# A change to a kernel

A Trainium2 kernel in raw Bass. Each change is traced through the code before it is run; then its result is given, and at the end why.

## The inputs

The reference program's inputs, by name, type and shape:

~~~text
x: float32 [2048, 512]
src: int32 [32768]
dst: int32 [32768]
edge_weight: float32 [32768]
L0_gnn_weight: float32 [512, 512]
L0_ffn_Wg: float32 [512, 8]
L0_ffn_bg: float32 [8]
L0_ffn_W1: float32 [8, 512, 64]
L0_ffn_b1: float32 [8, 64]
L0_ffn_W2: float32 [8, 64, 512]
L0_ffn_b2: float32 [8, 512]
~~~

## The kernel

This version passes the check below. Parts that the changes do not touch are left out, as marked.

~~~python
import concourse.bass as bass
from concourse import mybir
from contextlib import ExitStack
F32 = mybir.dt.float32
F16 = mybir.dt.float16
I32 = mybir.dt.int32
U32 = mybir.dt.uint32
ALU = mybir.AluOpType
ACT = mybir.ActivationFunctionType
AX = mybir.AxisListType
P = 128
N, D, E = 2048, 512, 32768
NE, FF = 8, 64
NB = N // P
KD = D // P
KF = NE * FF // P
T = E // P
RB = 4
PARTS = 2
CT = (T * 3 // 8, T * 5 // 8)
C0 = (0, CT[0])
GT = (7, 11)
GTM = max(GT)
CAP = tuple(g * P for g in GT)
Q = tuple(NB * g for g in GT)
Q0 = (0, Q[0])
QM = max(Q)
STEP = 8
STEPS = tuple(c // STEP for c in CT)
S0 = (0, STEPS[0])
TI = 4
SUB = tuple(tuple(min(TI, g - t) for t in range(0, g, TI)) for g in GT)
SUBS = tuple(len(n) for n in SUB)
SLOTS = 2 * GTM
SLOT0 = ((GTM - GT[0], GTM), (0, GTM))
OUTER = GTM - GT[0]
INNER = 2 * GT[0]
FOLDED = 2
assert FOLDED * TI == 2 * KD and all(n == TI for n in SUB[1][:FOLDED])
assert OUTER * 2 * D == 4 * STEP * P and 3 * NB * T + RB * T <= INNER * 2 * D
STACK = 96
SC_W = 4096.0
SC_X = 256.0
SC_M = 256.0
SC_H = 256.0
SC_C = 256.0
EPS = 1e-5
MAGIC = float(0x5F3759DF)
class Order:
    def __init__(self, eng, sem, alone):
        self.eng, self.sem, self.alone = eng, sem, alone
        self.done, self.k, self.i = 0, 0, None
    def loop(self, i, per, times):
        self.i, self.per, self.times, self.k = i, per, times, 0
    def end(self):
        assert self.k == self.per, f"{self.k} completions in a turn"
        self.done += self.per * self.times
        self.i, self.k = None, 0
    def mark(self, ins):
        ins.then_inc(self.sem, 1)
        if self.i is None:
            self.done += 1
            return self.done
        self.k += 1
        return self.i * self.per + (self.done + self.k)
    def __call__(self, ins, alone=False):
        value = self.mark(ins)
        if alone:
            self.alone(self.eng, self.sem, value)
        else:
            self.eng.wait_ge(self.sem, value)
def gnn_moe(nc, x, src, dst, w, wg, gate_w, gate_b, w1, b1, w2, b2, out, h_dram, cap=CAP):
    ctx = ExitStack()
    with ctx:
        def sb(name, shape, dt):
            return ctx.enter_context(nc.sbuf_tensor(name, shape, dt))
        def sem(name):
            return ctx.enter_context(nc.semaphore(name))
# ... lines 79 to 163 left out
        bank = [ctx.enter_context(nc.psum_tensor(f"bank{i}", [P, D], F32)) for i in range(8)]
        H_BANK, X_BANK = (0, 1), (6, 7)
        SUM_BANK = (0, 1)
        SORT_BANK = (2, 3, 4, 5)
# ... lines 168 to 200 left out
        def wait(eng, semaphore, value):
            if not isinstance(value, int) or value > 0:
                eng.wait_ge(semaphore, value)
        def wait_alone(eng, semaphore, value):
            if not isinstance(value, int):
                value = eng.snap(eng.to_reg(value))
                eng.wait_ge(consts_made, 1)
            eng.wait_ge(semaphore, value)
# ... lines 209 to 222 left out
        NODES = (0, ((2, STEPS[0] - 2),), NB)
        DOUBLE = (STEPS[1] - NB + 2)
        FIRST = (0, ((2, DOUBLE), (DOUBLE, NB - 4)), NB)
        SECOND = (0, ((6, NB - 2),), NB + 3)
        def h_at(t, at):
            if at < INNER:
                return rows[:, bass.ds(t + OUTER, 1), :].rearrange("p o d -> p (o d)")
            return result[:, t - INNER, :].bitcast(F16)
        @block.sync
        def _(sp):
# ... lines 233 to 252 left out
            def store_h(t, h, at):
                sp.wait_ge(h_split, t + 1)
                sp.dma_start(h_dram[bass.ds(t * P, P), :], h_at(t, at)).then_inc(h_stored, 16)
            sweep(sp, store_h, 0, ((0, INNER),), NB)
            def store(b, h, at):
                sp.wait_ge(result_made, b + 1)
                sp.dma_start(out[bass.ds(b * P, P), :], result[:, h, :]).then_inc(stored[h], 16)
# ... lines 260 to 264 left out
        def _(g):
# ... lines 266 to 293 left out
            def scaled(whole, hi):
                own(nc.gpsimd.tensor_scalar(whole, whole, SC_M, None, ALU.mult))
                own(nc.gpsimd.tensor_copy(hi, whole))
            def split(n, whole, hi, lo):
                scaled(whole, hi)
                nc.gpsimd.tensor_tensor(lo, whole, hi, ALU.subtract).then_inc(weights_split, 1)
                g.wait_ge(weights_split, n)
# ... lines 301 to 311 left out
            def gather(n, h, at):
                c = at // NB
                wait_alone(g, staged, n + 1)
                for j in range(GT[c]):
                    g.indirect_dma_start(rows[:, SLOT0[c][h] + j, :], None, h_dram[:, :],
                                         bass.IndirectOffsetOnAxis(ap=at_i[:, h, j:j + 1], axis=0))\
                     .then_inc(gathered[h][j // TI], 16)
# ... lines 319 to 321 left out
            with g.If(spill > 0):
                with g.Fori(0, T) as t:
                    g.wait_ge(sp_read, t * NB + 1)
                    nc.gpsimd.tensor_copy(spill_at[:, :], dst_i[:, bass.ds(t, 1)]).then_inc(sp_idx, 1)
                    wait_alone(g, sp_idx, t + 1)
                    g.indirect_dma_start(spill_rows[:, :], None, h_dram[:, :],
                                         bass.IndirectOffsetOnAxis(ap=spill_at[:, 0:1], axis=0)).then_inc(sp_got, 16)
            sweep(g, gather, NB, ((NB, 2 * NB),), 2 * NB)
        @block.scalar
        def _(a):
# ... lines 332 to 350 left out
            def rows_of(t, h):
                wait(a, xnT_moved, t - 1)
                nc.scalar.activation(xn[:, h, :], acc[:, bass.ds(t, 1), :].rearrange("p o d -> p (o d)"),
                                     ACT.Identity, bias=shift[:, bass.ds(t, 1)], scale=rstd[:, bass.ds(t, 1)])\
                  .then_inc(xn_made, 1)
            def transposed_hi(t, h):
                a.wait_ge(xnT_moved, t + 1)
                wait(a, h_summed, t - 1)
                nc.scalar.activation(xnT[:, h, 0, :, :].rearrange("p k n -> p (k n)"), bank[X_BANK[h]][:, :],
                                     ACT.Copy, scale=SC_X).then_inc(xnT_hi, 1)
            def places_low(c, s, h):
                a.wait_ge(plain_made, s + (S0[c] + 1))
                for j in range(STEP):
                    last = nc.scalar.activation(rows_oh[h][:, 3, j // TI, :, j % TI], plain_oh[:, h, j // TI, :, j % TI],
                                                ACT.Copy, scale=w_low[:, bass.ds(s * STEP + (C0[c] + j), 1)])
                last.then_inc(low_made, 1)
            def copy_part(c):
                a.wait_ge(part_sorted, c + 1)
                for f in range(4):
                    nc.scalar.activation(sorted_f[:, f, Q0[c]:Q0[c] + Q[c]], bank[SORT_BANK[f]][:, 0:Q[c]], ACT.Copy)\
                      .then_inc(part_copied, 1)
                a.wait_ge(part_copied, 4 * (c + 1))
            def stage(n, h, at):
                c = at // NB
                first = bass.ds(n * GT[c] + (Q0[c] - c * NB * GT[c]), GT[c])
                wait(a, sums_done, n - 1)
                nc.scalar.activation(at16[:, h, :, 0:GT[c]], sorted_f[:, 1:4, first], ACT.Copy)
                nc.scalar.activation(at_i[:, h, 0:GT[c]], sorted_f[:, 0, first], ACT.Copy).then_inc(staged, 1)
# ... lines 379 to 398 left out
            sweep(a, node, *NODES)
            def times_ratio(n, h, sub):
                pe_tiles = (n - (h + NB)) * (8 * TI) + (16 * TI + 8 * NB * SUB[0][sub])
                a.wait_ge(gathered[h][sub], pe_tiles)
                wait(a, folded, (n - NB) * FOLDED + (sub - 1))
                for t in range(TI):
                    last = nc.scalar.activation(ratio_rows[:, sub, t, :], rows[:, SLOT0[1][h] + sub * TI + t, 0:D],
                                                ACT.Copy, scale=ratio[:, bass.ds((n - NB) * GT[1] + (sub * TI + t), 1)])
                last.then_inc(ratio_rows_made, 1)
            def first_sweep(n, h, at):
                if at < DOUBLE:
                    places_low(1, n * 2 + 2, 0)
                    places_low(1, n * 2 + 3, 1)
                elif at < NB - 4:
                    places_low(1, n + (DOUBLE + 2), h)
                elif at == NB - 2:
                    copy_part(1)
                stage(n + 2, h, at + 2)
# ... lines 417 to 419 left out
            a.wait_ge(ratio_made, 1)
            for sub in range(FOLDED):
                times_ratio(NB, 0, sub)
            def second_sweep(p, h, at):
                b, d, bh = p - 1, p - 2, 1 - h
# ... lines 425 to 436 left out
                    a.wait_ge(shared_made, d + 1)
                    nc.scalar.activation(sharedT[:, h, 0, :, :].rearrange("p k n -> p (k n)"), shared[:, h, :],
                                         ACT.Copy).then_inc(shared_hi, 1)
                if at < NB - 2:
                    stage(p + (NB + 2), h, NB)
                if at < NB:
                    wait_alone(a, mean_known, p + 1)
                    nc.scalar.activation(xn[:, h, :], row, ACT.Square, bias=neg_mean[:, h:h + 1],
                                         accum_out=squares[:, h:h + 1]).then_inc(squares2_made, 1)
                if 1 <= at < NB + 1:
                    a.wait_ge(top_known, b + 1)
                    nc.scalar.activation(tanh_half[:, bh, :], lead[:, bh, :], ACT.Tanh, scale=0.5).then_inc(tanh_done, 1)
                if at < NB - 1:
                    times_ratio(p + (NB + 1), bh, 1)
                if at < NB:
                    wait_alone(a, shift_known, p + 1)
                    nc.scalar.activation(xn[:, h, :], row, ACT.Identity, bias=shift[:, h:h + 1],
                                         scale=rstd[:, h:h + 1]).then_inc(y_made, 1)
                if 1 <= at < NB + 1:
                    a.wait_ge(up_done, b + 1)
                    for k in range(KF):
                        last = nc.scalar.activation(hidden[:, bh, k * P:(k + 1) * P], bank[UP][:, k * P:(k + 1) * P],
                                                    ACT.Gelu, bias=b1_col[:, k:k + 1], scale=1.0 / (SC_X * SC_M))
                    last.then_inc(hidden_made, 1)
            sweep(a, second_sweep, *SECOND)
        @block.vector
        def _(v):
            own = Order(v, vec, wait_alone)
            def rsqrt_newton(y, xv, t):
                nc.vector.tensor_scalar(y.bitcast(I32), xv.bitcast(I32), -0.5, MAGIC, ALU.mult, ALU.add)
                own(nc.vector.tensor_scalar(xv, xv, -0.5, None, ALU.mult))
                for _ in range(3):
                    if y.shape[-1] == 1:
                        own(nc.vector.scalar_tensor_tensor(t, y, y, xv, ALU.mult, ALU.mult))
                    else:
                        own(nc.vector.tensor_tensor(t, y, y, ALU.mult))
                        own(nc.vector.tensor_tensor(t, t, xv, ALU.mult))
                    own(nc.vector.scalar_tensor_tensor(y, t, 1.5, y, ALU.add, ALU.mult))
            v.wait_ge(s_src, 16)
            own(nc.vector.tensor_scalar(block_i[:, :], src_i[:, :], 7, None, ALU.logical_shift_right))
            own(nc.vector.tensor_copy(block16[:, :], block_i[:, :]))
            v.wait_ge(consts_made, 1)
            for b in range(NB):
                last = nc.vector.tensor_scalar(onehot[:, b, :], block16[:, :], float(b), None, ALU.is_equal)
            own(last)
            for r in range(NB // RB):
                some = slice(r * RB, (r + 1) * RB)
                nc.vector.tensor_tensor_scan(counted[:, some, :].rearrange("p b c -> p (b c)"), keep,
                                             onehot[:, some, :].rearrange("p b c -> p (b c)"),
                                             0.0, ALU.mult, ALU.add).then_inc(onehot_made, 1)
            nc.vector.tensor_scalar(local_i[:, :], src_i[:, :], P - 1, None, ALU.bitwise_and)
            part = [slice(C0[c], C0[c] + CT[c]) for c in range(PARTS)]
            for c in range(PARTS):
                last = nc.vector.tensor_scalar(first_tile[:, part[c]], block16[:, part[c]], float(GT[c]), None, ALU.mult)
            own(last)
            v.wait_ge(s_edge, 32)
            nc.vector.tensor_copy(field[:, 1, :], local_i[:, :])
            nc.vector.tensor_copy(field[:, 0, :], dst_i[:, :])
            own(nc.vector.tensor_scalar(field[:, 2, :], w_in[:, :], SC_W, None, ALU.mult))
            own(nc.vector.scalar_tensor_tensor(field[:, 3, :], w_in[:, :], SC_W, field[:, 2, :],
                                               ALU.mult, ALU.subtract))
            nc.vector.tensor_copy(w_low[:, :], field[:, 3, :]).then_inc(w_low_made, 1)
            for r in range(NB // RB):
                v.wait_ge(counts_summed, r + 1)
                for q in range(2):
                    two = slice(r * RB + 2 * q, r * RB + 2 * q + 2)
                    last = nc.vector.scalar_tensor_tensor(
                        picked[:, two, :].rearrange("p b c -> p (b c)"), bank[2 * r + q][:, :], 2047.0,
                        onehot[:, two, :].rearrange("p b c -> p (b c)"), ALU.min, ALU.mult)
                last.then_inc(picked_made, 1)
            v.wait_ge(ranks_summed, 1)
            rank = bank[0][:, 0:T]
            for c in range(PARTS):
                nc.vector.tensor_scalar(unfit[:, part[c]], bank[0][:, part[c]], float(cap[c]), 0.0, ALU.is_ge, ALU.add,
                                        accum_out=unfit_sum[:, c:c + 1])
            own(nc.vector.tensor_copy(rank_i[:, :], rank))
            own(nc.vector.tensor_scalar(slot_i[:, 1, :], rank_i[:, :], 7, None, ALU.logical_shift_right))
            nc.vector.tensor_tensor(unfit16[:, :], unfit_sum[:, 0:1], unfit_sum[:, 1:2], ALU.add).then_inc(unfit_made, 1)
            own(nc.vector.tensor_scalar(slot_i[:, 0, :], rank_i[:, :], P - 1, None, ALU.bitwise_and))
            own(nc.vector.tensor_tensor(first_tile[:, :], first_tile[:, :], slot_i[:, 1, :], ALU.add))
            nc.vector.tensor_copy(slot[:, 0, :], slot_i[:, 0, :])
            own(nc.vector.scalar_tensor_tensor(slot[:, 1, :], unfit[:, :], 4096.0, first_tile[:, :],
                                               ALU.mult, ALU.add))
            v.wait_ge(s_x[3], 16)
            done = 3 * NB // 4
            for b in range(done, NB):
                last = nc.vector.bn_stats(stats[:, b - done, :], acc[:, b, :])
            own(last)
            for b in range(done, NB):
                last = nc.vector.bn_aggr(mv[:, b - done, :], stats[:, b - done, :])
            own(last)
            nc.vector.tensor_scalar(neg_mean[:, done:], mv[:, :, 0], -1.0, None, ALU.mult)
            nc.vector.tensor_scalar(var[:, done:], mv[:, :, 1], EPS, None, ALU.add)
            v.wait_ge(squares_made, 1)
            own(nc.vector.tensor_scalar(var[:, :done], squares[:, :done], 1.0 / D, EPS, ALU.mult, ALU.add))
            rsqrt_newton(rstd[:, :], var[:, :], newton[:, :])
            nc.vector.tensor_tensor(shift[:, :], neg_mean[:, :], rstd[:, :], ALU.mult).then_inc(rstd_made, 1)
            for k in range(KD):
                v.wait_ge(wgT_hi, k + 1)
                nc.vector.scalar_tensor_tensor(wgT[:, 1, k, :], bank[2 + k][:, :], SC_M, wgT[:, 0, k, :],
                                               ALU.mult, ALU.subtract).then_inc(wgT_split, 1)
            v.wait_ge(consts_made, 2)
            def transposed_low(t, h):
                v.wait_ge(xnT_hi, t + 1)
                nc.vector.scalar_tensor_tensor(xnT[:, h, 1, :, :].rearrange("p k n -> p (k n)"), bank[X_BANK[h]][:, :],
                                               SC_X, xnT[:, h, 0, :, :].rearrange("p k n -> p (k n)"),
                                               ALU.mult, ALU.subtract).then_inc(xnT_split, 1)
            def h_low(t, h, at):
                v.wait_ge(h_hi, t + 1)
                nc.vector.scalar_tensor_tensor(h_at(t, at)[:, D:2 * D], bank[H_BANK[h]][:, :], SC_H / (SC_X * SC_M),
                                               h_at(t, at)[:, 0:D], ALU.mult, ALU.subtract).then_inc(h_split, 1)
            def spread(tiles, groups, ti, width):
                return tiles.rearrange("p (g t) -> p g t", t=ti).unsqueeze(2).to_broadcast([P, groups, width, ti])
            def repeated(table, groups, width, ti):
                return table[:, 0:width, :].unsqueeze(1).to_broadcast([P, groups, width, ti])
            def places_plain(c, s, h):
                wait(v, places_used, s + (S0[c] - 1))
                G = STEP // TI
                at = bass.ds(s * STEP + C0[c], STEP)
                nc.vector.tensor_tensor(plain_oh[:, h], repeated(iota_t, G, P, TI), spread(slot[:, 0, at], G, TI, P),
                                        ALU.is_equal).then_inc(plain_made, 1)
            def places(c, s, h):
                G = STEP // TI
                at = bass.ds(s * STEP + C0[c], STEP)
                nc.vector.tensor_tensor(tile_oh[:, h, :, 0:Q[c], :], repeated(iota_t, G, Q[c], TI),
                                        spread(slot[:, 1, at], G, TI, Q[c]), ALU.is_equal)
                v.wait_ge(plain_made, s + (S0[c] + 1))
                for f in range(3):
                    last = nc.vector.tensor_tensor(rows_oh[h][:, f], plain_oh[:, h], spread(field[:, f, at], G, TI, P),
                                                   ALU.mult)
                last.then_inc(places_made, 1)
            def node(t, h, at):
                if at < STEPS[0] - 1:
                    places_plain(0, t + 1, 1 - h)
                if at < NB - 1:
                    transposed_low(t + 1, 1 - h)
                if at > 0:
                    h_low(t - 1, 1 - h, at - 1)
                if at < STEPS[0] - 1:
                    places(0, t + 1, 1 - h)
                elif at == NB - 2:
                    places_plain(1, 0, 0)
                elif at == NB - 1:
                    places(1, 0, 0)
            places_plain(0, 0, 0)
            transposed_low(0, 0)
            places(0, 0, 0)
            sweep(v, node, *NODES)
            h_low(NB - 1, 1, NB - 1)
            def select_plain(n, h, at):
                v.wait_ge(staged, n + 1)
                wait(v, wsel_made, n)
                G = SUBS[at // NB]
                nc.vector.tensor_tensor(plain_sel[:, 0:G, :, :], repeated(iota_t, G, P, TI),
                                        spread(at16[:, h, 0, 0:G * TI], G, TI, P), ALU.is_equal)\
                  .then_inc(sel_made, 1)
            def select(n, h, at, half):
                G = SUBS[at // NB]
                first = FOLDED * (half * (at // NB))
                v.wait_ge(sel_made, n + 1)
                nc.vector.tensor_tensor(wsel[:, h, half, first:G], plain_sel[:, first:G, :, :],
                                        spread(at16[:, h, 1 + half, first * TI:G * TI], G - first, TI, P),
                                        ALU.mult).then_inc((high_made, wsel_made)[half], 1)
            def select_all(n, h, at):
                select_plain(n, h, at)
                select(n, h, at, 0)
                select(n, h, at, 1)
            def fold(n, h, sub):
                v.wait_ge(ratio_rows_made, (n - NB) * FOLDED + (sub + 1))
                low = rows[:, SLOT0[1][h] + sub * TI:SLOT0[1][h] + (sub + 1) * TI, D:2 * D]
                nc.vector.tensor_tensor(low, low, ratio_rows[:, sub, :, :], ALU.add).then_inc(folded, 1)
            def add_messages(n, b, h):
                v.wait_ge(sums_done, n + 1)
                row = acc[:, bass.ds(b, 1), :].rearrange("p o d -> p (o d)")
                nc.vector.scalar_tensor_tensor(row, bank[SUM_BANK[h]][:, :], 1.0 / (SC_W * SC_H), row,
                                               ALU.mult, ALU.add).then_inc(sums_read, 1)
            def places_all(s, h):
                places_plain(1, s, h)
                places(1, s, h)
            places_all(1, 1)
            select_all(0, 0, 0)
            def first_sweep(n, h, at):
                if at == 0:
                    places_all(2, 0)
                select_all(n + 1, 1 - h, at + 1)
                if at == 0:
                    places_all(3, 1)
                elif at < DOUBLE:
                    places_all(n * 2 + 2, 0)
                    places_all(n * 2 + 3, 1)
                elif at < NB - 4:
                    places_all(n + (DOUBLE + 2), h)
                add_messages(n, n, h)
            sweep(v, first_sweep, *FIRST)
            v.wait_ge(sums_read, NB)
            v.wait_ge(part_copied, 4 * PARTS)
            own(nc.vector.tensor_scalar(ratio_den[:, :], sorted_f[:, 2, Q0[1]:], 0.0, None, ALU.is_equal))
            own(nc.vector.tensor_tensor(ratio_den[:, :], ratio_den[:, :], sorted_f[:, 2, Q0[1]:], ALU.add))
            own(nc.vector.reciprocal(ratio_den[:, :], ratio_den[:, :]))
            nc.vector.tensor_tensor(ratio[:, :], ratio_den[:, :], sorted_f[:, 3, Q0[1]:], ALU.mult).then_inc(ratio_made, 1)
            for sub in range(FOLDED):
                fold(NB, 0, sub)
            v.wait_ge(spill_known, 1)
            spill = v.value_load(spill_i[0:1, 0:1], min_val=0, max_val=E)
            with v.If(spill > 0):
                for half in range(2):
                    nc.vector.tensor_tensor(spill_w[:, half, :], field[:, 2 + half, :], unfit[:, :], ALU.mult)\
                      .then_inc((sp_read, sp_sel)[half], 1)
                with v.Fori(0, T) as t:
                    v.wait_ge(sp_sel, t * (2 * NB + 1) + 1)
                    nc.vector.tensor_copy(spill_src[:, :], src_i[:, bass.ds(t, 1)]).then_inc(sp_sel, 1)
                    with v.Fori(0, NB) as b:
                        turn = t * NB + b
                        v.wait_ge(sp_sel, turn * 2 + t + 2)
                        for half in range(2):
                            last = nc.vector.tensor_scalar(spill_sel[:, half, :], iota[:, :], spill_src[:, 0:1],
                                                           spill_w[:, half, bass.ds(t, 1)], ALU.is_equal, ALU.mult)
                        last.then_inc(sp_sel, 1)
                        v.wait_ge(sp_sel, turn * 2 + t + 3)
                        nc.vector.tensor_scalar(spill_src[:, :], spill_src[:, :], -float(P), None, ALU.add)\
                          .then_inc(sp_sel, 1)
                        v.wait_ge(sp_sum, turn + 1)
                        row = acc[:, bass.ds(b, 1), :].rearrange("p o d -> p (o d)")
                        nc.vector.scalar_tensor_tensor(row, bank[GATE][:, :], 1.0 / (SC_W * SC_H), row,
                                                       ALU.mult, ALU.add).then_inc(sp_read, 1)
                v.wait_ge(sp_read, T * NB + 1)
            def finish(p, bh, at):
                v.wait_ge(down_done, p - 2)
                if at >= 5:
                    v.wait_ge(stored[bh], (p - (3 + bh)) * 8)
                nc.vector.scalar_tensor_tensor(result[:, bh, :], bank[DOWN][:, :], 1.0 / (SC_C * SC_M),
                                               acc[:, bass.ds(p - 3, 1), :].rearrange("p o d -> p (o d)"),
                                               ALU.mult, ALU.add).then_inc(result_made, 1)
            def second_sweep(p, h, at):
                b, d, bh = p - 1, p - 2, 1 - h
                row = acc[:, bass.ds(p, 1), :].rearrange("p o d -> p (o d)") if at < NB else None
                if 3 <= at and at != NB + 1:
                    finish(p, bh, at)
                if at < NB - 1:
                    select_all(p + (NB + 1), bh, NB)
                if 2 <= at < NB + 2:
                    v.wait_ge(hidden_made, d + 1)
                    v.wait_ge(spread_done, d + 1)
                    nc.vector.tensor_tensor(shared[:, h, :], hidden[:, h, :], bank[SHARE][:, :], ALU.mult)\
                      .then_inc(shared_made, 1)
                if 1 <= at < NB + 1:
                    v.wait_ge(yT_hi, b + 1)
                    nc.vector.scalar_tensor_tensor(xnT[:, bh, 1, :, :].rearrange("p k n -> p (k n)"), bank[XT2][:, :],
                                                   SC_X, xnT[:, bh, 0, :, :].rearrange("p k n -> p (k n)"),
                                                   ALU.mult, ALU.subtract).then_inc(yT_split, 1)
                if at < NB - 1:
                    fold(p + (NB + 1), bh, 0)
                if at < NB:
                    v.wait_ge(sums_done, p + (NB + 1))
                    nc.vector.scalar_tensor_tensor(row, bank[SUM_BANK[h]][:, :], 1.0 / (SC_W * SC_H), row,
                                                   ALU.mult, ALU.add, accum_out=sums[:, h:h + 1]).then_inc(sums_read, 1)
                    v.wait_ge(sums_read, p + (NB + 1))
                    nc.vector.tensor_scalar(neg_mean[:, h:h + 1], sums[:, h:h + 1], -1.0 / D, None, ALU.mult)\
                      .then_inc(mean_known, 1)
                if 1 <= at < NB + 1:
                    v.wait_ge(gate_done, b + 1)
                    own(nc.vector.scalar_tensor_tensor(logits[:, bh, :], bank[GATE][:, 0:NE], 1.0 / (SC_X * SC_M),
                                                       gate_bias[:, :], ALU.mult, ALU.add), alone=True)
                    own(nc.vector.max(top[:, bh, :], logits[:, bh, :]))
                    nc.vector.tensor_tensor(lead[:, bh, :], top[:, bh, 0:1], top[:, bh, 1:2], ALU.subtract)\
                      .then_inc(top_known, 1)
                    own(nc.vector.max_index(top_at[:, bh, :], top[:, bh, :], logits[:, bh, :]))
                    nc.vector.tensor_copy(top_f[:, bh, :], top_at[:, bh, 0:2])
                if 2 <= at < NB + 2:
                    v.wait_ge(shared_hi, d + 1)
                    nc.vector.tensor_tensor(sharedT[:, h, 1, :, :].rearrange("p k n -> p (k n)"), shared[:, h, :],
                                            sharedT[:, h, 0, :, :].rearrange("p k n -> p (k n)"), ALU.subtract)\
                      .then_inc(shared_split, 1)
                if at == NB + 1:
                    finish(p, bh, at)
                if at < NB:
                    v.wait_ge(squares2_made, p + 1)
                    own(nc.vector.tensor_scalar(var[:, h:h + 1], squares[:, h:h + 1], 1.0 / D, EPS, ALU.mult, ALU.add))
                    rsqrt_newton(rstd[:, h:h + 1], var[:, h:h + 1], newton[:, h:h + 1])
                    nc.vector.tensor_tensor(shift[:, h:h + 1], neg_mean[:, h:h + 1], rstd[:, h:h + 1], ALU.mult)\
                      .then_inc(shift_known, 1)
                if 1 <= at < NB + 1:
                    v.wait_ge(tanh_done, b + 1)
                    nc.vector.tensor_scalar(top_share[:, bh, 0:1], tanh_half[:, bh, :], 0.5 * SC_C, 0.5 * SC_C,
                                            ALU.mult, ALU.add)
                    own(nc.vector.tensor_scalar(top_share[:, bh, 1:2], tanh_half[:, bh, :], -0.5 * SC_C, 0.5 * SC_C,
                                                ALU.mult, ALU.add))
                    nc.vector.tensor_scalar(share[:, bh, :], iota8[:, :], top_f[:, bh, 0:1], top_share[:, bh, 0:1],
                                            ALU.is_equal, ALU.mult)
                    own(nc.vector.tensor_scalar(second_share[:, bh, :], iota8[:, :], top_f[:, bh, 1:2],
                                                top_share[:, bh, 1:2], ALU.is_equal, ALU.mult))
                    own(nc.vector.tensor_tensor(share[:, bh, :], share[:, bh, :], second_share[:, bh, :], ALU.add))
                    own(nc.vector.tensor_copy(share16[:, bh, 0:2, 0:NE],
                                              share[:, bh, :].unsqueeze(1).to_broadcast([P, 2, NE])))
                    nc.vector.tensor_tensor(share16[:, bh, 2, 0:NE], share[:, bh, :], share16[:, bh, 0, 0:NE],
                                            ALU.subtract).then_inc(share_made, 1)
                if at < NB - 1:
                    fold(p + (NB + 1), bh, 1)
            sweep(v, second_sweep, *SECOND, order=own, per=2 * (3 + 8 + 4))
        @block.tensor
        def _(pe):
            def split_product(out_ap, pairs, more=()):
                terms = [t for (lh, ll), (rh, rl) in pairs for t in ((lh, rh), (lh, rl), (ll, rh))] + list(more)
                for n, (left, right) in enumerate(terms):
                    last = nc.tensor.matmul(out_ap, left, right, start=(n == 0), stop=(n == len(terms) - 1))
                return last
            pe.wait_ge(consts_made, 1)
            for r in range(NB // RB):
                pe.wait_ge(onehot_made, r + 1)
                for q in range(2):
                    two = slice(r * RB + 2 * q, r * RB + 2 * q + 2)
                    nc.tensor.matmul(bank[2 * r + q][:, :], ones[:, :],
                                     counted[:, two, :].rearrange("p b c -> p (b c)"), start=True, stop=False)
                    last = nc.tensor.matmul(bank[2 * r + q][:, :], tri[:, :],
                                            onehot[:, two, :].rearrange("p b c -> p (b c)"), start=False, stop=True)
                last.then_inc(counts_summed, 1)
            for r in range(NB // RB):
                pe.wait_ge(picked_made, r + 1)
                for b in range(r * RB, (r + 1) * RB):
                    last = nc.tensor.matmul(bank[0][:, 0:T], ident16[:, :], picked[:, b, :],
                                            start=(b == 0), stop=(b == NB - 1))
            last.then_inc(ranks_summed, 1)
            pe.wait_ge(s_wg, 16)
            for k in range(KD):
                for e in range(KD):
                    last = nc.tensor.transpose(bank[2 + k][:, e * P:(e + 1) * P], wg_in[:, e, k * P:(k + 1) * P],
                                               ident[:, :])
                last.then_inc(wgT_moved, 1)
            pe.wait_ge(unfit_made, 1)
            nc.tensor.matmul(bank[1][:, 0:1], ones[:, :], unfit16[:, :], start=True, stop=True)\
                .then_inc(unfit_summed, 1)
            def transpose_node(t, h):
                pe.wait_ge(xn_made, t + 1)
                wait(pe, xnT_split, t - 1)
                for k in range(KD):
                    last = nc.tensor.transpose(bank[X_BANK[h]][:, k * P:(k + 1) * P], xn[:, h, k * P:(k + 1) * P],
                                               ident[:, :])
                last.then_inc(xnT_moved, 1)
            def move(c, s, h, start=False, stop=False):
                pe.wait_ge(places_made, s + (S0[c] + 1))
                pe.wait_ge(low_made, s + (S0[c] + 1))
                for j in range(STEP):
                    for f in range(4):
                        last = nc.tensor.matmul(bank[SORT_BANK[f]][:, 0:Q[c]], rows_oh[h][:, f, j // TI, :, j % TI],
                                                tile_oh[:, h, j // TI, 0:Q[c], j % TI],
                                                start=start and j == 0, stop=stop and j == STEP - 1)
                last.then_inc(places_used, 1)
                if stop:
                    pe.wait_ge(xnT_split, NB if c else STEPS[0])
                    nc.tensor.matmul(bank[7][:, 0:P], ones[:, :], ones[:, :], start=True, stop=True)\
                        .then_inc(part_sorted, 1)
            def node(t, h, at):
                if at < NB - 1:
                    transpose_node(t + 1, 1 - h)
                pe.wait_ge(xnT_split, t + 1)
                wait(pe, h_split, t - 1)
                split_product(bank[H_BANK[h]][:, :],
                              [((xnT[:, h, 0, k, :], xnT[:, h, 1, k, :]), (wgT[:, 0, k, :], wgT[:, 1, k, :]))
                               for k in range(KD)]).then_inc(h_summed, 1)
                if at < STEPS[0]:
                    move(0, t, h, start=at == 0, stop=at == STEPS[0] - 1)
            transpose_node(0, 0)
            pe.wait_ge(wgT_split, KD)
            sweep(pe, node, *NODES)
            def messages(n, h, at, sub):
                c = at // NB
                if sub == 0:
                    pe.wait_ge(wsel_made, n + 1)
                    wait(pe, sums_read, n - 1)
                before = 8 * NB * (SUB[0][sub] if sub < SUBS[0] else 0) if c else 0
                tiles = SUB[c][sub]
                pe.wait_ge(gathered[h][sub], (n - (h + c * NB)) * (8 * tiles) + (16 * tiles + before))
                products = ((0, 0), (0, 1), (1, 0))
                if c and sub < FOLDED:
                    products = products[:2]
                    pe.wait_ge(folded, (n - NB) * FOLDED + (sub + 1))
                for t in range(tiles):
                    for half, cols in products:
                        last = nc.tensor.matmul(bank[SUM_BANK[h]][:, :], wsel[:, h, half, sub, :, t],
                                                rows[:, SLOT0[c][h] + sub * TI + t, cols * D:(cols + 1) * D],
                                                start=(sub == 0 and t == 0 and half == 0 and cols == 0),
                                                stop=(sub == SUBS[c] - 1 and t == tiles - 1 and half == 1))
                if sub == SUBS[c] - 1:
                    last.then_inc(sums_done, 1)
            pe.wait_ge(part_copied, 4)
            def first_sweep(n, h, at):
                if at == 0:
                    move(1, 0, 0, start=True)
                    move(1, 1, 1)
                    move(1, 2, 0)
                    pe.wait_ge(h_split, NB)
                    messages(n, h, at, 0)
                    messages(n, h, at, 1)
                elif at == 1:
                    messages(n, h, at, 0)
                    move(1, 3, 1)
                    messages(n, h, at, 1)
                elif at < DOUBLE:
                    move(1, n * 2, 0)
                    messages(n, h, at, 0)
                    move(1, n * 2 + 1, 1)
                    messages(n, h, at, 1)
                else:
                    messages(n, h, at, 0)
                    if at < NB - 2:
                        move(1, n + DOUBLE, h, stop=at == NB - 3)
                    messages(n, h, at, 1)
            sweep(pe, first_sweep, *FIRST)
            pe.wait_ge(part_copied, 8)
            pe.wait_ge(spill_known, 1)
            spill = pe.value_load(spill_i[0:1, 0:1], min_val=0, max_val=E)
            with pe.If(spill > 0):
                with pe.Fori(0, T) as t:
                    wait_alone(pe, sp_got, t * 16 + 16)
                    with pe.Fori(0, NB) as b:
                        turn = t * NB + b
                        pe.wait_ge(sp_sel, turn * 2 + t + 3)
                        pe.wait_ge(sp_read, turn + 1)
                        split_product(bank[GATE][:, :], [((spill_sel[:, 0, :], spill_sel[:, 1, :]),
                                                          (spill_rows[:, 0:D], spill_rows[:, D:2 * D]))])\
                            .then_inc(sp_sum, 1)
            pe.wait_ge(weights_split, 4)
            def transpose_shares(d, h):
                pe.wait_ge(share_made, d + 1)
                wait(pe, shareT_made, d)
                nc.tensor.transpose(bank[SHARE_T][0:STACK, 0:P // 2].bitcast(F16),
                                    share16[:, h].rearrange("p s e -> p (s e)"), ident16[:, :])\
                    .then_inc(shareT_moved, 1)
            def spread_shares(d, h):
                pe.wait_ge(shareT_made, d + 1)
                wait(pe, shared_made, d)
                for k in range(KF):
                    last = nc.tensor.matmul(bank[SHARE][:, k * P:(k + 1) * P], expert_rows[:, k, :],
                                            shareT[:, h, :], start=True, stop=True)
                last.then_inc(spread_done, 1)
            def second_sweep(p, h, at):
                b, d, bh = p - 1, p - 2, 1 - h
                if at < NB:
                    messages(p + NB, h, NB, 0)
                if 2 <= at < NB + 1:
                    transpose_shares(d, h)
                if at < NB:
                    messages(p + NB, h, NB, 1)
                if 2 <= at < NB + 1:
                    spread_shares(d, h)
                if 1 <= at < NB + 1:
                    pe.wait_ge(y_made, b + 1)
                    wait(pe, yT_split, b)
                    for k in range(KD):
                        last = nc.tensor.transpose(bank[XT2][:, k * P:(k + 1) * P], xn[:, bh, k * P:(k + 1) * P],
                                                   ident[:, :])
                    last.then_inc(yT_moved, 1)
                if at < NB:
                    messages(p + NB, h, NB, 2)
                if 1 <= at < NB + 1:
                    pe.wait_ge(yT_split, b + 1)
                    halves_of = [(xnT[:, bh, 0, k, :], xnT[:, bh, 1, k, :]) for k in range(KD)]
                    split_product(bank[GATE][:, 0:NE], [(halves_of[k], (gws[:, 0, k, :], gws[:, 1, k, :]))
                                                        for k in range(KD)]).then_inc(gate_done, 1)
                    wait(pe, hidden_made, b)
                    for f in range(KF):
                        cols = slice(f * P, (f + 1) * P)
                        last = split_product(bank[UP][:, cols], [((w1s[:, 0, k, cols], w1s[:, 1, k, cols]), halves_of[k])
                                                                 for k in range(KD)])
                    last.then_inc(up_done, 1)
                if at == NB:
                    transpose_shares(b, bh)
                    spread_shares(b, bh)
                if 2 <= at < NB + 2:
                    pe.wait_ge(shared_split, d + 1)
                    wait(pe, result_made, d)
                    split_product(bank[DOWN][:, :],
                                  [((sharedT[:, h, 0, k, :], sharedT[:, h, 1, k, :]),
                                    (w2s[:, 0, k, :], w2s[:, 1, k, :])) for k in range(KF)],
                                  more=[(shareT[:, h, :], b2s[:, :])]).then_inc(down_done, 1)
            sweep(pe, second_sweep, *SECOND)
_INS = ['x', 'src', 'dst', 'edge_weight', 'L0_gnn_weight', 'L0_ffn_Wg', 'L0_ffn_bg', 'L0_ffn_W1', 'L0_ffn_b1',
        'L0_ffn_W2', 'L0_ffn_b2']
def kernel(**inputs):
    import numpy as _np
    import concourse.bacc as _bacc
    from concourse import mybir as _mybir
    from concourse.bass_utils import run_bass_kernel_spmd as _run
    nc = _bacc.Bacc("TRN2", target_bir_lowering=False, num_devices=1)
    arrays, args = {}, []
    for name in _INS:
        a = _np.ascontiguousarray(inputs[name])
        arrays[f"in_{name}_dram"] = a
        args.append(nc.dram_tensor(f"in_{name}_dram", a.shape, _mybir.dt.from_np(a.dtype), kind="ExternalInput").ap())
    out = nc.dram_tensor("out_dram", (N, D), _mybir.dt.float32, kind="ExternalOutput").ap()
    h_dram = nc.dram_tensor("h_dram", (N, 2 * D), _mybir.dt.float16, kind="Internal").ap()
    gnn_moe(nc, *args, out, h_dram)
    r = _run(nc, [arrays], core_ids=[0])
    return r.results[0]["out_dram"]
~~~

## The check

Each version is built for the chip and then run in the instruction-level simulator with its race detector on. The run must end, and the outputs must be finite and agree with the reference within bounds. A version can fail by a data race, a semaphore race, a deadlock, NaN or inf, wrong values, a read of memory that it has not written, or a refusal by the build. The simulator fills memory that was never written with NaN and refuses most reads of bytes that still belong to an earlier tile.

## Change 1, to the kernel above

~~~diff
--- before.py
+++ after.py
@@ -634,8 +634,6 @@
             own(nc.vector.tensor_tensor(ratio_den[:, :], ratio_den[:, :], sorted_f[:, 2, Q0[1]:], ALU.add))
             own(nc.vector.reciprocal(ratio_den[:, :], ratio_den[:, :]))
             nc.vector.tensor_tensor(ratio[:, :], ratio_den[:, :], sorted_f[:, 3, Q0[1]:], ALU.mult).then_inc(ratio_made, 1)
-            for sub in range(FOLDED):
-                fold(NB, 0, sub)
             v.wait_ge(spill_known, 1)
             spill = v.value_load(spill_i[0:1, 0:1], min_val=0, max_val=E)
             with v.If(spill > 0):
@@ -660,6 +658,8 @@
                         nc.vector.scalar_tensor_tensor(row, bank[GATE][:, :], 1.0 / (SC_W * SC_H), row,
                                                        ALU.mult, ALU.add).then_inc(sp_read, 1)
                 v.wait_ge(sp_read, T * NB + 1)
+            for sub in range(FOLDED):
+                fold(NB, 0, sub)
             def finish(p, bh, at):
                 v.wait_ge(down_done, p - 2)
                 if at >= 5:
@@ -925,6 +925,6 @@
         args.append(nc.dram_tensor(f"in_{name}_dram", a.shape, _mybir.dt.from_np(a.dtype), kind="ExternalInput").ap())
     out = nc.dram_tensor("out_dram", (N, D), _mybir.dt.float32, kind="ExternalOutput").ap()
     h_dram = nc.dram_tensor("h_dram", (N, 2 * D), _mybir.dt.float16, kind="Internal").ap()
-    gnn_moe(nc, *args, out, h_dram)
+    gnn_moe(nc, *args, out, h_dram, cap=(790, 1290))
     r = _run(nc, [arrays], core_ids=[0])
     return r.results[0]["out_dram"]
~~~

### Trace

1. The hunks, in order.
 - Hunk 1 removes, on Vector, the two `fold(NB, 0, sub)` calls placed before `v.wait_ge(spill_known, 1)`. They touch `rows`, `ratio_rows`, `ratio_rows_made` and `folded`.
 - Hunk 2 puts the same two calls after the `v.If(spill > 0)` block.
 - Hunk 3 passes `cap=(790, 1290)` in place of `CAP` = (896, 1408). It touches `unfit`, `unfit_sum`, `slot[:, 1]` and the spill count.

2. Is the spill path now taken? Part 0 has 96 tiles, 12288 edges over 16 blocks, a mean of 768. Part 1 has 20480 edges, a mean of 1280. With random sources some block very likely exceeds 790 or 1290, so `spill > 0` and every engine's spill block runs.

3. Where do the folds get their data? `fold(NB, 0, 0)` waits for `ratio_rows_made` >= 1. Scalar increments it after `gathered[0][0]` >= 0 + 64 + 512 = 576, which includes the gather for n = 16. GpSimd issues that gather in `sweep(g, gather, NB, ...)`, after its own spill block. That block waits for `sp_read` >= t * 16 + 1, and `sp_read` comes from Vector's spill block. With the folds first, a taken spill would close a cycle. With the folds after, Vector finishes the spill, GpSimd passes it, and Scalar can fill `ratio_rows`.

4. Does another engine need `folded` during the spill? Scalar's `times_ratio(NB, 0, 0)` and `(NB, 0, 1)` compute values -1 and 0, so `wait` skips both. PE needs `folded` >= 1 in `messages(16, 0, 16, 0)`, after its own spill block. `sp_sum` does not depend on it. No cycle remains there.

5. Vector's spill counts. The two `spill_w` writes give `sp_read` = 1 and `sp_sel` = 1.
 - t = 0: wait 1, the copy makes 2. b = 0: wait 2, the selector makes 3, wait 3, the subtraction makes 4. b = 1 waits 2 + 2 = 4. After b = 15 the count is 34.
 - t = 1 waits 33 + 1 = 34. Middle, t = 128, b = 0: turn 2048, wait 4096 + 128 + 2 = 4226; increments so far are 1 + 128 * 33 + 1 = 4226.
 - Last, t = 255, b = 15: turn 4095, the selector wait is 8190 + 257 = 8447, and the count before it is 1 + 255 * 33 + 1 + 30 = 8447.
 - `sp_read` ends at 1 + 4096 = 4097, which is what `T * NB + 1` asks.

6. PE at turn 0 waits for `sp_got` 16, `sp_sel` 3 and `sp_read` 1, all reachable. Could it overwrite `bank[GATE]` under Vector's read? Turn k waits for `sp_read` >= k + 1, which follows the read of turn k - 1. Could Vector overwrite `spill_sel` under PE? Each turn ends after `sp_sum` >= turn + 1, so the matmuls are complete. The same chain separates two updates of one `acc` row.

7. GpSimd at t = 1 waits for `sp_read` >= 17. That follows `sp_sum` 16, hence `sp_got` 16, so both `spill_at` and `spill_rows` are free. `sp_idx` >= t + 1 orders the index copy before the indirect DMA. The full 16 means landed data, as the Trainium skill's DMA page says.

8. PE's earlier banks: `pe.wait_ge(part_copied, 8)` closes Scalar's reads of banks 2 to 5, and `xnT_split` was waited for on banks 6 and 7. The number of `GATE` and the placement of the `spill_*` buffers are in left-out lines.

9. Does the gather for n = 16 overrun rows in use while the last spill turns run? It waits for `staged` >= 17, and `stage(16)` waited for `sums_done` >= 15, so messages 14, the previous user of half 0, are done. The spill uses `spill_rows`, not `rows`, by name.

10. Values under the new caps. An edge with rank >= 790 in part 0 gets `unfit` = 1 and slot tile + 4096, which matches no `iota_t` value. Rank 789 still lies in tile 6 of 7, and 1289 in tile 10 of 11. Emptied slots sort to zeros: index 0 is a legal row and the weight is 0. `ratio_den` turns a zero into 1, so the reciprocal stays finite.

11. The spill adds exactly the unfit edges. `spill_w` multiplies `field[2]` and `field[3]` by `unfit`, and `spill_src` loses 128 per block and is compared with `iota`. The scale 1 / (SC_W * SC_H) matches `add_messages`. These rows are added before `second_sweep` takes `sums`, so the mean and variance see them.

12. Weighing: the riskiest new access is Vector's fold of `rows` after the taken spill. `v.wait_ge(ratio_rows_made, ...)` closes it, and the gather behind it can now be reached. Remaining doubt lies in unseen aliases of the spill buffers and the never-before-needed path. The forecast is a pass.

Verdict before the run: it passes the check (chance of passing: 84 in 100).

### Result

The version passed the check.

## Why change 1 passed

A near version deadlocked:

~~~text
DeadlockException: Deadlock detected!
simulate(): machine quiescent with 15 timeline(s) still parked — deadlock:
  Core 0: ACT waits for PL, PL waits for DVE, DVE waits for ACT.
  The program has branches, so an instruction said to be still to come may never run.
  Core 0: ACT is stuck at I-1330 (Act
~~~

From that version to this one:

~~~diff
--- before.py
+++ after.py
@@ -635,6 +635,4 @@
             own(nc.vector.reciprocal(ratio_den[:, :], ratio_den[:, :]))
             nc.vector.tensor_tensor(ratio[:, :], ratio_den[:, :], sorted_f[:, 3, Q0[1]:], ALU.mult).then_inc(ratio_made, 1)
-            for sub in range(FOLDED):
-                fold(NB, 0, sub)
             v.wait_ge(spill_known, 1)
             spill = v.value_load(spill_i[0:1, 0:1], min_val=0, max_val=E)
@@ -661,4 +659,6 @@
                                                        ALU.mult, ALU.add).then_inc(sp_read, 1)
                 v.wait_ge(sp_read, T * NB + 1)
+            for sub in range(FOLDED):
+                fold(NB, 0, sub)
             def finish(p, bh, at):
                 v.wait_ge(down_done, p - 2)
~~~

The most fragile place is the hand-over between a taken spill path and the first folds. `fold(NB, 0, 0)` waits for `ratio_rows_made`. Scalar raises that only after `a.wait_ge(gathered[h][sub], pe_tiles)` with `pe_tiles` = 0 + 64 + 512 = 576. The gathers of the first sweep give 8 * 4 * 16 = 512, so the gather for n = 16 is needed. GpSimd issues it in the `sweep(g, gather, NB, ...)` printed after its spill block, and that block waits for `sp_read`, which Vector's spill block raises.

The near version has the folds before `with v.If(spill > 0)`. Its message names this ring: ACT waits for PL (likely `gathered`), PL for DVE (likely `sp_read`), DVE for ACT (likely `ratio_rows_made`). The printed part of the message names the engines and one instruction of ACT, not the semaphores.

Here the folds stand after `v.wait_ge(sp_read, T * NB + 1)`, so Vector serves all 4096 turns first. The rule comes from the code: an engine executes its waits in program order.

The kernel at the start also has the folds first. It was protected by `CAP` = (896, 1408): presumably no block overflowed, so `spill` stayed 0 and GpSimd skipped its wait.

The trace in hindsight. The forecast was right. Step 3 decided it: it found the ring and saw that moving the folds opens it. Step 4 rightly added that PE needs `folded` only after its own spill block. The recounts agree: 576, 4226, 8447 and 4097.

Step 2 rested on an estimate from random sources. The near version's deadlock supports it, since that ring needs a taken spill. Steps 6, 8 and 9 rested partly on left-out lines (the number of `GATE`, the placement of the spill buffers). Step 9 also passed over the assert `OUTER * 2 * D == 4 * STEP * P`, which suggests that `rows_oh` shares outer slots of `rows`. The pass shows no fault there in the simulator and settles nothing about a chip.

To carry over. When a limit is lowered so that a skipped conditional path runs, follow every wait that stands before that path on each engine, and check that its producer is not itself queued behind the same path on another engine.
